# A change to a kernel

A Trainium2 kernel in raw Bass for eight cores. Each change is traced through the code before it is run; then its result is given, and at the end why.

## The inputs

From the reference program:

~~~python
kernel_name = 'mk_xattn_ffn_d4_seqx_r8_2d1d85'
~~~

The reference program's inputs, by name, type and shape, before any split over the cores:

~~~text
x: float32 [16, 64, 512]
ctx_4096: float32 [16, 64, 512]
mask_BxSxS2_ff0: float32 [16, 64, 64]
mask_1x1xSxS2_ff0: float32 [1, 1, 64, 64]
L0_xattn_Wq_w: float32 [512, 512]
L0_xattn_Wq_b: float32 [512]
L0_xattn_Wk_w: float32 [512, 512]
L0_xattn_Wk_b: float32 [512]
L0_xattn_fn_w: float32 [512]
L0_xattn_qn_w: float32 [512]
L0_xattn_kn_w: float32 [512]
L0_ffn_base_W: float32 [512, 512]
L0_ffn_gate_W: float32 [28, 512]
L0_ffn_lora_A: float32 [28, 8, 512]
L0_ffn_lora_B: float32 [28, 512, 8]
L1_xattn_wq: float32 [512, 4096]
L1_xattn_wk: float32 [512, 1024]
L1_xattn_wv: float32 [512, 1024]
L1_xattn_wo: float32 [4096, 512]
L1_ffn_weight_packed: int32 [8192, 16]
L1_ffn_weight_scale: float16 [8192, 1]
L1_ffn_weight_var_mask: bool [8192]
L1_ffn_bias: float32 [512]
L2_xattn_Wq: float32 [4096, 512]
L2_xattn_Wk: float32 [1024, 512]
L2_xattn_Wv: float32 [1024, 512]
L2_xattn_Wo: float32 [512, 4096]
L2_xattn_q_norm_w: float32 [128]
L2_xattn_k_norm_w: float32 [128]
L2_ffn_router_w: float32 [4, 512]
L2_ffn_A: float32 [4, 16, 512]
L2_ffn_B: float32 [4, 512, 16]
L3_xattn_Wq: float32 [512, 4096]
L3_xattn_Wk: float32 [512, 512]
L3_xattn_Wv: float32 [512, 512]
L3_xattn_Wo: float32 [4096, 512]
L3_ffn_W_base: float32 [512, 512]
L3_ffn_b_base: float32 [512]
L3_ffn_A_w: float32 [16, 512]
L3_ffn_B_w: float32 [512, 16]
L3_ffn_router_w: float32 [8, 512]
L3_ffn_cores: float32 [8, 16, 16]
~~~

## The kernel

This version passes the check below. Parts that the changes do not touch are left out, as marked.

~~~python
from contextlib import ExitStack
import concourse.bass as bass
import numpy as np
from concourse import mybir
F32 = mybir.dt.float32
F32R = mybir.dt.float32r
F16 = mybir.dt.float16
I32 = mybir.dt.int32
U32 = mybir.dt.uint32
U8 = mybir.dt.uint8
ALU = mybir.AluOpType
ACT = mybir.ActivationFunctionType
AX_X = mybir.AxisListType.X
P = 128
CORES = 8
B, S, D = 16, 64, 512
BPC = B // CORES
KC = D // P
HD = 128
HEADS = 32
GH = 4
GROUPS = HEADS // GH
NEG = -1.0e30
NKV = 8 * HD
C_BLK, C_COS, C_SIN, C_IOTA, C_END = 0, 128, 256, 384, 416
LAYERS = ("L1", "L2", "L3")
LAG_Q, LAG_S, LAG_P, LAG_O = 1, 2, 3, 4
STEPS = GROUPS + LAG_O
class Ffn:
    def __init__(self, name, phase, base, bias, experts, rank, mix, scale):
        self.name, self.phase, self.base, self.bias, self.experts, self.rank = name, phase, base, bias, experts, rank
        self.mix, self.scale = mix, scale
        self.wide = experts * rank
        self.chunks = 2 if self.wide > P else 1
        self.chunk = self.wide // self.chunks if self.chunks > 1 else P
        self.down = (rank if mix else self.wide) + experts
F0 = Ffn("F0", 1, True, False, 28, 8, False, 2.0)
F1 = Ffn("F1", 3, True, True, 0, 0, False, 1.0)
F2 = Ffn("F2", 5, False, False, 4, 16, False, 4.0)
F3 = Ffn("F3", 7, True, True, 8, 16, True, 2.0)
FFNS = {f.name: f for f in (F0, F1, F2, F3)}
VALUE_STEPS = (1, 2)
def layer_blocks(lay):
    out = []
    for i in range(STEPS):
        if i < GROUPS:
            out.append((lay, "q", i))
        if lay == "L2" and i in VALUE_STEPS:
            out.append(("L2", "v", VALUE_STEPS.index(i)))
        if 0 <= i - LAG_O:
            out.append((lay, "o", i - LAG_O))
    return out
STREAM = [("L0", "k"), ("L0", "q"), ("L1", "k", 0), ("L1", "k", 1), ("L1", "v", 0), ("F0", "base"), ("L1", "v", 1)] + layer_blocks("L1")
STREAM += [("L2", "k", 0), ("F1", "base"), ("L2", "k", 1)] + layer_blocks("L2")
STREAM += [("L3", "k", "ctx"), ("L3", "v", "ctx")] + layer_blocks("L3") + [("F3", "base")]
def weight_of(block):
    return block[:2] if block[2:] in (("ctx",), ("x",)) else block
WEIGHTS = list(dict.fromkeys(weight_of(b_) for b_ in STREAM if b_[0] != "F1"))
F1_BLOCK = STREAM.index(("F1", "base"))
RING, HIGH = 10, 4
ROWS_IN = 6
PLAIN_QUERIES = {"L0": 1, "L1": 4, "L2": 4, "L3": 1}
SPLIT_OUTPUTS = {"L1": (), "L2": (4, 5, 6), "L3": (4, 5, 6, 7)}
def native(block):
    if block[1] == "q":
        return len(block) == 2 or block[2] < PLAIN_QUERIES[block[0]]
    if block[1] == "o":
        return block[2] not in SPLIT_OUTPUTS[block[0]]
    return block[1] == "base" or block[0] in ("L0", "L1")
SPLITTED = [b_ for b_ in STREAM if not native(b_)]
SPLIT_AT = {("L1", i_): ("L1", "q", i_ + 2) for i_ in range(2, 6)}
SPLIT_AT.update({("L2", i_): ("L2", "q", i_ + 4) for i_ in range(4)})
SPLIT_AT.update({("L2", i_): ("L2", "o", i_) for i_ in (4, 5, 6)})
SPLIT_AT.update({("L3", i_): ("L3", "q", i_ + 3) for i_ in range(1, 5)})
SPLIT_AT.update({("L3", i_): ("L3", "o", i_ - 1) for i_ in (5, 6, 7, 8)})
SPLIT_AT.update({("L1", 8): ("L2", "k", 0), ("L1", 9): ("L2", "k", 1), ("L1", 10): ("L2", "v", 0), ("L2", 8): ("L3", "k", "ctx"), ("L2", 9): ("L3", "v", "ctx")})
BLOCK = KC * D
VALUES = [("L2", "v", 0), ("L2", "v", 1)]
DENSE = [b_ for b_ in STREAM if b_[1] in ("k", "q", "v") and b_ not in VALUES]
X_BLOCKS = [("L3", "k", "x"), ("L3", "v", "x")]
DENSE[DENSE.index(("L3", "q", 1)):DENSE.index(("L3", "q", 1))] = X_BLOCKS
GATES = ["F0", "F2", "F3"]
for f_, before_ in (("F0", ("L1", "v", 0)), ("F2", ("L3", "k", "ctx")), ("F3", ("L3", "q", GROUPS - 1))):
    DENSE.insert(DENSE.index(before_) + 1, (f_, "gate"))
SPLIT_PHASES = [2, 4, 6]
TURNS = [("x", 0), ("L0", "k"), ("L0", "q"), ("x", 1), ("L1", "k", 0), ("x", 2), ("L1", "k", 1)]
TURNS += [("L1", "q", g_) for g_ in range(GROUPS)]
TURNS += [("x", 3), ("L2", "k", 0), ("x", 4), ("L2", "k", 1)] + [("L2", "q", g_) for g_ in range(GROUPS)]
TURNS += [("x", 5), ("L3", "k", "ctx"), ("x", 6), ("L3", "q", 0), ("L3", "k", "x")] + [("L3", "q", g_) for g_ in range(1, GROUPS)] + [("x", 7)]
NORMED = [d_ for d_ in DENSE if d_[0] == "L2" and d_[1] in "kq"]
ROWS = [t_ for t_ in TURNS if t_[0] in ("L0", "L1", "L2", "L3")]
ROTATED = [t_ for t_ in ROWS if t_[0] == "L1"]
POOL_ADDS = [("L1", "k", 1)] + [("L1", "q", g_) for g_ in range(LAG_O, GROUPS)]
GROUP_USES = {lay_: [(lay_, g_) for g_ in range(GROUPS)] for lay_ in LAYERS}
SCORES = ["L0"] + GROUP_USES["L1"] + GROUP_USES["L2"] + GROUP_USES["L3"] + ["F3"]
PTURNS = ["L0", "F0"] + GROUP_USES["L1"] + GROUP_USES["L2"] + ["F2"] + GROUP_USES["L3"] + ["F3"]
OUTS = GROUP_USES["L1"] + GROUP_USES["L2"] + GROUP_USES["L3"]
SPLIT_OUTS = [u_ for u_ in OUTS if u_[1] in SPLIT_OUTPUTS[u_[0]]]
SUMS = ["L0", "F0", "L1", "F1", "L2", "F2", "L3", "F3"]
def build(nc, a, out):
    with ExitStack() as ctx:
        def sb(name, cols, dt=F32):
            return ctx.enter_context(nc.sbuf_tensor(name, [P, cols], dt))
        def sem(name):
            return ctx.enter_context(nc.semaphore(name))
        o_banks = ctx.enter_context(nc.psum_tensor("o_banks", [P, 2 * 512], F32))
        bank = [ctx.enter_context(nc.psum_tensor(f"bank{i}", [P, 512], F32)) for i in range(6)]
        dense_bank, turn_bank, score_bank, pt_bank, sum_bank = bank[0:2], bank[2], bank[3], bank[4], bank[5]
        o_by_batch = o_banks[:, :].rearrange("p (b f) -> p b f", b=BPC)[:, :, 0:256]
# ... lines 110 to 113 left out
        for i in range(RING):
            with nc.sbuf_tensor(f"w_ring{i}", [P, BLOCK], F32) as loaded_block:
                ring.append(loaded_block)
            low.append(sb(f"w_low{i}", BLOCK, F32R))
        high = [sb(f"w_high{i}", BLOCK, F32R) for i in range(HIGH)]
        l0_rows = sb("l0_rows", 2 * D)
        c_nat, feat = l0_rows[:, 0:D], l0_rows[:, D:2 * D]
        x32 = c_nat
        gate_w = sb("gate_w", KC * F0.down)
        identity, cst = sb("identity", P), sb("cst", C_END)
        bias_rows = {"F1": sb("bias_F1", D), "F3": sb("bias_F3", D)}
        row_in = bias_rows["F1"][0:ROWS_IN, :]
        cT32 = sb("cT32", KC * P)[:, :].rearrange("p (c r) -> p c r", c=KC)
        m1, m2 = sb("m1", 4 * S), sb("m2", 4 * S)
        with nc.sbuf_tensor("up_F0", [P, 2 * D], F32) as up_f0:
            up = {"F0": up_f0}
        oT_lo = [sb(f"oT_lo{i}", GH * P, F32R)[:, :].rearrange("p (h r) -> p h r", h=GH) for i in range(2)]
        up.update({"F2": sb("up_F2", D), "F3": sb("up_F3", D)})
        cores = sb("cores", P)
        rows = [sb(f"rows{i}", D) for i in range(2)]
        rope_a, rope_b = sb("rope_a", D), sb("rope_b", D)
        squares, bk_row = rope_b, rope_a[:, :]
        kT = [sb(f"kT{i}", NKV) for i in range(2)]
        v = [sb(f"v{i}", NKV) for i in range(2)]
        qT = [sb(f"qT{i}", GH * P) for i in range(2)]
        s_sb = sb("s_sb", 512)
        probs = [sb(f"probs{i}", 512) for i in range(2)]
        pT = [sb(f"pT{i}", 512) for i in range(2)]
        xT32 = probs[0][:, :].rearrange("p (c r) -> p c r", c=KC)
        oT, oT_hi = [], []
        for i in range(2):
            with nc.sbuf_tensor(f"oT{i}", [P, GH * P], F32) as whole_output:
                oT.append(whole_output[:, :].rearrange("p (h r) -> p h r", h=GH))
            oT_hi.append(sb(f"oT_hi{i}", GH * P, F32R)[:, :].rearrange("p (h r) -> p h r", h=GH))
        hm = sb("hm", 2 * P)
        mT = sb("mT", P)
        packed, scale16, mask_words = sb("packed", 2 * D, I32), sb("scale16", 2 * D, F16), sb("mask_words", D // 2, I32)
        nib, scales = up["F0"][:, :].bitcast(I32), l0_rows[:, :]
        mask8 = mask_words[:, :].bitcast(U8)
        small = sb("small", 192)
        idx8 = sb("idx8", 8, U32)
        ident = identity[:, :]
        blk = cst[:, C_BLK:C_BLK + P]
        iota = cst[:, C_IOTA:C_IOTA + 32]
        stats, mv, rstd = small[:, 0:6], small[:, 6:8], small[:, 8:9]
        mx, sm, rc = small[:, 12:16], small[:, 16:20], small[:, 20:24]
        ss, rn = small[:, 24:28], small[:, 28:32]
        feat_ss, feat_r = small[:, 32:33], small[:, 33:34]
        ss0 = {"q": small[:, 34:35], "k": small[:, 35:36]}
        r0 = {"q": small[:, 36:37], "k": small[:, 37:38]}
        eps5, eps6, eps_q = small[:, 9:10], small[:, 10:11], small[:, 11:12]
        qk_w = small[:, 48:52]
        lg, top8, idxf = small[:, 56:88], small[:, 88:96], small[:, 96:98]
        gate_d, gate_e, gate_a, gate_r = [small[:, 98 + i:99 + i] for i in range(4)]
        norm_w, tables = small[:, 162:163], small[:, 164:188]
        fn_t, _, _, qn_t, kn_t, norms = [tables.rearrange("p (c r) -> p r c", r=ROWS_IN)[:, i, :] for i in range(ROWS_IN)]
        gates, gates2 = small[:, 104:132], small[:, 132:160]
        s_x, s_ctx, s_ident, s_cst, s_rows = sem("x_loaded"), sem("ctx_loaded"), sem("ident_loaded"), sem("cst_loaded"), sem("rows_loaded")
        s_up0, s_f1, s_up, s_gate = sem("up_F0_loaded"), sem("f1_loaded"), sem("up_loaded"), sem("gate_loaded")
        s_mask, s_bias = sem("masks_loaded"), [sem("bias_F1_loaded"), sem("bias_F3_loaded")]
        s_out = sem("out_stored")
        loaded = [sem(f"loaded{i}") for i in range(RING)]
        f1_ready = sem("f1_ready")
        w_hi, w_lo = sem("w_hi"), sem("w_lo")
        dense_full, dense_free = sem("dense_full"), [sem(f"dense_free{i}") for i in range(2)]
        rows_ready, turn_full, turn_free = sem("rows_ready"), sem("turn_full"), sem("turn_free")
        ctx_turned, ctx_plain, ctx_hi, ctx_lo, feat_turned = sem("ctx_turned"), sem("ctx_plain"), sem("ctx_hi"), sem("ctx_lo"), sem("feat_turned")
        tables_full, tables_ready = sem("tables_full"), sem("tables_ready")
        rows_spread, bk_copied, k_biased = sem("rows_spread"), sem("bk_copied"), sem("l0_k_biased")
        xn_ready, x_added, sum_full = sem("xn_ready"), sem("x_added"), sem("sum_full")
        s_full, s_free, s_shift, s_exp = sem("scores_full"), sem("scores_free"), sem("scores_shifted"), sem("scores_exp")
# ... lines 185 to 195 left out
        def nth(uses, use):
            return uses.index(use) + 1
        def slot_loads(n):
            return len([m for m in range(n + 1) if m % RING == n % RING and m != F1_BLOCK])
        def at(*block_):
            return STREAM.index(block_)
        def summed(name):
            if name in LAYERS:
                return wo_done, nth(OUTS, (name, GROUPS - 1))
            return sum_full, nth([u for u in SUMS if u not in LAYERS], name)
        def used(n):
            block_ = STREAM[n]
            if block_[2:] == ("ctx",):
                block_ = block_[:2] + ("x",)
            if block_[1] == "o":
                return wo_done, nth(OUTS, (block_[0], block_[2]))
            if block_[1] == "base":
                return summed(block_[0])
            if block_ in VALUES:
                return v_full, nth(VALUES, block_)
            return dense_full, nth(DENSE, block_)
        HALVES = [slice(0, BLOCK // 2), slice(BLOCK // 2, BLOCK)]
        def high_area(n):
            return high[SPLITTED.index(STREAM[n]) % HIGH][:, :]
        def low_area(n):
            return low[n % RING][:, :]
        def by_chunk(area):
            return area.rearrange("p (c n) -> p c n", c=KC)
        def heads(ap):
            return ap.rearrange("p (h d) -> p h d", h=GH)
        def turned(ap):
            return ap.rearrange("p (c r) -> p c r", r=P)
        x_banks = (turn_bank, pt_bank)
        def l3_rows(of):
            return [(b if of == "x" else 1 - b, slice(b * S, (b + 1) * S)) for b in range(BPC)]
        def plain_x_ready(phase, j):
            return (turn_free, nth(TURNS, ("x", phase))) if j else (x_plain, phase + 1)
        spread = {"fn": o_banks[:, D:2 * D], "bk": sum_bank[:, :]}
        def split_in(lay, i):
            return [at(*SPLIT_AT[lay, i])] if (lay, i) in SPLIT_AT else []
        def last_group(lay):
            return lay, GROUPS - 1
        def phase_of(use):
            return SUMS.index(use if use in SUMS else use[0])
        def scored(use):
            return s_full, nth(SCORES, use)
        block = ctx.enter_context(nc.Block())
        @block.sync
        def _(sp):
            sp.dma_start(x[:, :], a["x"]).then_inc(s_x, 16)
            sp.dma_start(c_nat, a["ctx"]).then_inc(s_ctx, 16)
            for n, name in enumerate(STREAM):
                if name == ("L1", "k", 0):
                    sp.dma_start(cst[:, :], a["cst"]).then_inc(s_cst, 16)
                if name == ("F0", "base"):
                    sp.dma_start(gate_w[:, :], a["gF0"]).then_inc(s_gate, 16)
                if name == ("L1", "v", 1):
                    sp.dma_start(up["F0"][0:F0.chunk, :], a["upF0"]).then_inc(s_up0, 16)
                if name == ("L1", "q", 2):
                    sp.dma_start(m1[:, :], a["m1"]).then_inc(s_mask, 16)
# ... lines 256 to 260 left out
                if name == ("L1", "o", 2):
                    sp.dma_start(up["F2"][:, :], a["upF2"]).then_inc(s_up, 16)
                    sp.dma_start(up["F3"][:, :], a["upF3"]).then_inc(s_up, 16)
                    sp.dma_start(cores[:, :], a["cores"]).then_inc(s_up, 16)
                if name in (("L1", "q", 7), ("L3", "q", 4)):
                    f = F2 if name[0] == "L1" else F3
                    sp.wait_ge(dense_full, nth(DENSE, ((F0 if f is F2 else F2).name, "gate")))
                    sp.dma_start(gate_w[:, 0:KC * f.down], a["g" + f.name]).then_inc(s_gate, 16)
                if name == ("L1", "o", 3):
# ... lines 270 to 296 left out
        def _(act):
            def high_half(n, j):
                m = SPLITTED.index(STREAM[n])
                if j == 0:
                    act.wait_ge(loaded[n % RING], 16 * slot_loads(n))
                if j == 0 and m >= HIGH:
                    act.wait_ge(*used(STREAM.index(SPLITTED[m - HIGH])))
                half = HALVES[j]
                nc.scalar.activation(high_area(n)[:, half], ring[n % RING][:, half], ACT.Copy).then_inc(w_hi, 1)
            def high_w(n):
                high_half(n, 0)
                high_half(n, 1)
            steps = [0]
            def chain(ins):
                steps[0] += 1
                ins.then_inc(act_step, 1)
                act.wait_ge(act_step, steps[0])
            def root(dst, src, scale, eps, done):
                chain(nc.scalar.activation(dst, src, ACT.Ln, scale=scale, bias=eps))
                nc.scalar.activation(dst, dst, ACT.Exp, scale=-0.5).then_inc(done, 1)
            def norm_x(phase):
                act.wait_ge(var_x, phase + 1)
                root(rstd, mv[:, 1:2], 1.0, eps5, root_x)
            def norm_heads(use):
                act.wait_ge(var_heads, nth(NORMED, use))
                root(rn, ss, 1.0 / HD, eps5, root_heads)
            def by_half(area, j):
                return area[:, j * 2:j * 2 + 2, :]
            def x_turned(phase, j):
                if j == 0:
                    act.wait_ge(x_half, phase + 1)
                else:
                    act.wait_ge(turn_full, nth(TURNS, ("x", phase)))
                return turned(x_banks[j][:, 0:2 * P])
            def high_x(phase):
                act.wait_ge(*plain_x_ready(phase, 1))
                nc.scalar.activation(xT[0], turned(x32), ACT.Copy).then_inc(x_hi, 1)
            def plain_x(phase):
                for j in range(2):
                    src = x_turned(phase, j)
                    dst = xT32 if phase == 0 else turned(x32)
                    nc.scalar.activation(by_half(dst, j), src, ACT.Copy).then_inc(turn_free if j else x_plain, 1)
            def copy_turned(use, dst, src, scale=1.0):
                act.wait_ge(turn_full, nth(TURNS, use))
                nc.scalar.activation(dst, src, ACT.Copy, scale=scale).then_inc(turn_free, 1)
            def turned_keys(lay, j):
                use = (lay, "k", j)
                src = heads(turn_bank[:, :])
                if lay != "L3":
                    if lay == "L2":
                        act.wait_ge(norm_ready, 1)
                    copy_turned(use, heads(kT[LAYERS.index(lay)][:, j * D:(j + 1) * D]), src, norm_w if lay == "L2" else 1.0)
                    return
                act.wait_ge(*scored(last_group("L1")))
                act.wait_ge(turn_full, nth(TURNS, use))
                dst = kT[0][:, :].rearrange("p (h b k) -> p h b k", h=4, b=BPC)
                for i, (b, place) in enumerate(l3_rows(j)):
                    ins = nc.scalar.activation(dst[:, :, b, place], src[:, :, i * S:(i + 1) * S], ACT.Copy, scale=float(HD) ** -0.5)
# ... lines 355 to 371 left out
            def square_heads(use):
                n = DENSE.index(use)
                act.wait_ge(dense_full, n + 1)
                act.wait_ge(rows_ready, ROWS.index(use))
                nc.scalar.activation(squares[:, :], dense_bank[n % 2][:, :], ACT.Square).then_inc(squared, 1)
            def exp_scores(use, width, scale, total=None):
                act.wait_ge(s_shift, nth(SCORES, use))
                sv = s_sb[:, 0:width]
                if use[0] == "L3":
                    for j in range(4):
                        part = slice(j * P, (j + 1) * P)
                        ins = nc.scalar.activation(s_sb[:, part], score_bank[:, part], ACT.Exp, bias=mx[:, j:j + 1], accum_out=sm[:, j:j + 1])
                    ins.then_inc(s_exp, 1)
                elif total is None:
                    nc.scalar.activation(sv, sv, ACT.Exp, scale=scale).then_inc(s_exp, 1)
                else:
                    nc.scalar.activation(sv, sv, ACT.Exp, scale=scale, accum_out=total).then_inc(s_exp, 1)
            def copy_probs(use, width=512, rows_=P, scale=1.0):
                n = PTURNS.index(use)
                act.wait_ge(pt_full, n + 1)
                if n >= 2 and PTURNS[n - 2] in OUTS:
                    act.wait_ge(o_full, nth(OUTS, PTURNS[n - 2]))
                elif n >= 2:
                    act.wait_ge(*summed(PTURNS[n - 2]))
                nc.scalar.activation(pT[n % 2][0:rows_, 0:width], pt_bank[0:rows_, 0:width], ACT.Copy, scale=scale).then_inc(pt_ready, 1)
            def copy_o(use):
                n = OUTS.index(use)
                act.wait_ge(o_full, n + 1)
                if n >= 2:
                    act.wait_ge(wo_done, n - 1)
                dst = (oT_hi if use in SPLIT_OUTS else oT)[n % 2].rearrange("p h (b r) -> p b h r", b=BPC)
                nc.scalar.activation(dst, o_by_batch.rearrange("p b (h r) -> p b h r", h=GH), ACT.Copy).then_inc(o_copied, 1)
# ... lines 404 to 420 left out
            def l0_rows_of(j):
                return rows[ROWS.index(("L0", j)) % 2][:, :]
# ... lines 423 to 441 left out
            def ffn(f, between=None):
                act.wait_ge(gate_in, ("F0", "F2", "F3").index(f.name) + 1)
                if f.mix:
                    nc.scalar.activation(gates[:, 0:f.experts], gates[:, 0:f.experts], ACT.Exp, accum_out=gate_a).then_inc(gate_out, 1)
                else:
                    nc.scalar.activation(gate_e, gate_d, ACT.Exp).then_inc(gate_out, 1)
                if between:
                    between()
                copy_probs(f.name, f.chunks * P, f.chunk, 1.0 if f.mix else f.scale)
                if f.mix:
                    act.wait_ge(s_full, nth(SCORES, f.name))
                    nc.scalar.activation(mT[:, :], score_bank[:, 0:P], ACT.Copy, scale=f.scale).then_inc(mx_ready, 1)
            def copy_queries(use):
                n = OUTS.index(use)
                if n >= 2:
                    act.wait_ge(*scored(OUTS[n - 2]))
                copy_turned((use[0], "q", use[1]), qT[n % 2][:, :].rearrange("p (b h r) -> p h b r", b=BPC, h=GH),
                            turn_bank[:, :].rearrange("p (h b r) -> p h b r", h=GH, b=BPC))
# ... lines 460 to 565 left out
        def _(dve):
            steps = [0]
            def mark(ins):
                steps[0] += 1
                ins.then_inc(dve_step, 1)
                return steps[0]
            def chain(ins):
                dve.wait_ge(dve_step, mark(ins))
            def low_w(n):
                m = SPLITTED.index(STREAM[n])
                dve.wait_ge(w_hi, 2 * m + 2)
                nc.vector.tensor_tensor(low_area(n), ring[n % RING][:, :], high_area(n).bitcast(F32), ALU.subtract).then_inc(w_lo, 1)
            def low_x(phase):
                dve.wait_ge(x_hi, SPLIT_PHASES.index(phase) + 1)
                nc.vector.tensor_tensor(xT[1], turned(x32), xT[0].bitcast(F32), ALU.subtract).then_inc(x_lo, 1)
            def layer_norm(phase, between=None):
                chain(nc.vector.bn_stats(stats, x[:, :]))
                nc.vector.bn_aggr(mv, stats).then_inc(var_x, 1)
                if between:
                    between()
                dve.wait_ge(root_x, phase + 1)
                if phase >= 1:
                    dve.wait_ge(turn_full, nth(TURNS, ("x", phase - 1)))
                nc.vector.tensor_scalar(xn[:, :], x[:, :], mv[:, 0:1], rstd, ALU.subtract, ALU.mult).then_inc(xn_ready, 1)
            def add_sum(name, biases=0):
                if biases:
                    dve.wait_ge(bias_added, biases)
                dve.wait_ge(*summed(name))
                nc.vector.tensor_tensor(x[:, :], sum_bank[:, :], x[:, :], ALU.add).then_inc(x_added, 1)
                dve.wait_ge(x_added, nth(SUMS, name))
            def rows_of(use):
                n = ROWS.index(use)
                if n >= 1:
                    dve.wait_ge(rows_ready, n)
                if n >= 2:
                    dve.wait_ge(turn_full, nth(TURNS, ROWS[n - 2]))
                return rows[n % 2][:, :]
# ... lines 603 to 619 left out
            def norm_heads(use):
                n = DENSE.index(use)
                dst = rows_of(use)
                dve.wait_ge(squared, 3 + nth(NORMED, use))
                nc.vector.tensor_reduce(ss, heads(squares[:, :]), AX_X, ALU.add).then_inc(var_heads, 1)
                dve.wait_ge(root_heads, nth(NORMED, use))
                nc.vector.tensor_tensor(heads(dst), heads(dense_bank[n % 2][:, :]), rn.unsqueeze(2).to_broadcast([P, GH, HD]), ALU.mult)\
                    .then_inc(rows_ready, 1)
                dve.wait_ge(rows_ready, nth(ROWS, use))
                dve.sem_inc(dense_free[n % 2], 1)
            def copy_rows(use):
                n = DENSE.index(use)
                dst = rows_of(use)
                dve.wait_ge(dense_full, n + 1)
                nc.vector.tensor_copy(dst, dense_bank[n % 2][:, :]).then_inc(rows_ready, 1)
                dve.wait_ge(rows_ready, nth(ROWS, use))
                dve.sem_inc(dense_free[n % 2], 1)
            def take_rows(use):
                {"L1": rope, "L2": norm_heads, "L3": copy_rows}[use[0]](use)
            def gates_top2(f, bank_):
                e, w = f.experts, f.wide
                if e < 8:
                    chain(nc.vector.memset(lg[:, e:8], -3.0e38))
# ... lines 643 to 650 left out
                first = mark(nc.vector.tensor_scalar(gates[:, 0:e], iota[:, 0:e], idxf[:, 0:1], None, ALU.is_equal))
                dve.wait_ge(gate_out, 1 + ("F0", "F2").index(f.name))
                total = mark(nc.vector.tensor_scalar(gate_a, gate_e, 1.0, None, ALU.add))
                second = mark(nc.vector.tensor_scalar(gates2[:, 0:e], iota[:, 0:e], idxf[:, 1:2], gate_e, ALU.is_equal, ALU.mult))
# ... lines 655 to 659 left out
            def gates_all(f, bank_):
                e, r = f.experts, f.rank
                chain(nc.vector.tensor_reduce(gate_d, bank_[:, r:r + e], AX_X, ALU.max))
                nc.vector.tensor_scalar(gates[:, 0:e], bank_[:, r:r + e], gate_d, None, ALU.subtract).then_inc(gate_in, 1)
                dve.wait_ge(gate_out, 3)
                chain(nc.vector.reciprocal(gate_r, gate_a))
                return bank_[:, 0:r].unsqueeze(1).to_broadcast([P, e, r])
            def middle(f):
                n = DENSE.index((f.name, "gate"))
                dve.wait_ge(dense_full, n + 1)
                dve.wait_ge(zeroed, 1)
                h = (gates_all if f.mix else gates_top2)(f, dense_bank[n % 2])
                e = f.experts
                nc.vector.scalar_tensor_tensor(out=hm[:, 0:f.wide].rearrange("p (e r) -> p e r", e=e), in0=h, scalar=gate_r,
                                               in1=gates[:, 0:e].unsqueeze(2).to_broadcast([P, e, f.rank]),
                                               op0=ALU.mult, op1=ALU.mult).then_inc(p_ready, 1)
                dve.wait_ge(p_ready, nth(PTURNS, f.name))
                dve.sem_inc(dense_free[n % 2], 1)
            def f1_nibbles(part):
                if part:
                    chain(nc.vector.tensor_scalar(packed[:, :], packed[:, :], 15, None, ALU.bitwise_and))
                else:
                    chain(nc.vector.tensor_scalar(nib, packed[:, :], 4, 15, ALU.logical_shift_right, ALU.bitwise_and))
            def f1_scales(part):
                if part:
                    chain(nc.vector.tensor_tensor(scales, scale16[:, :], scales, ALU.mult))
                else:
                    dve.wait_ge(s_f1, 3 * 16)
                    chain(nc.vector.tensor_scalar(scales, mask8, 0.5, 0.5, ALU.mult, ALU.add))
            def f1_weight(half):
                dve.wait_ge(*used(F1_BLOCK - RING))
                dst = ring[F1_BLOCK % RING][:, HALVES[half]].rearrange("p (s n) -> p s n", s=2)
                of_half = slice(half * D, (half + 1) * D)
                for part, src in enumerate((packed[:, :], nib)):
                    nc.vector.scalar_tensor_tensor(out=dst[:, part, :], in0=src[:, of_half], scalar=-8.0, in1=scales[:, of_half],
                                                   op0=ALU.add, op1=ALU.mult).then_inc(f1_ready, 1)
            dve.wait_ge(s_x, 16)
# ... lines 697 to 737 left out
            def attend(lay):
                wide = lay == "L3"
                w = P if wide else S
                sv = s_sb[:, 0:4 * w].rearrange("p (j k) -> p j k", j=4)
                def shift_scores(use):
                    dve.wait_ge(p_ready, PTURNS.index(use))
                    dve.wait_ge(s_full, nth(SCORES, use))
                    src = score_bank[:, 0:4 * w].rearrange("p (j k) -> p j k", j=4)
                    if not wide:
                        m = m1 if lay == "L1" else m2
                        nc.vector.scalar_tensor_tensor(out=s_sb[:, 0:4 * w], in0=score_bank[:, 0:4 * w], scalar=float(HD) ** -0.5, in1=m[:, :],
                                                       op0=ALU.mult, op1=ALU.add).then_inc(s_free, 1)
                        dve.wait_ge(s_free, nth(SCORES, use))
                        src = sv
                    if wide:
                        nc.vector.tensor_reduce(mx, src, AX_X, ALU.max, negate=True).then_inc(s_shift, 1)
                        return
                    chain(nc.vector.tensor_reduce(mx, src, AX_X, ALU.max))
                    nc.vector.tensor_tensor(sv, src, mx.unsqueeze(2).to_broadcast([P, 4, w]), ALU.subtract).then_inc(s_shift, 1)
                def low_o(use):
                    n = OUTS.index(use)
                    dve.wait_ge(o_copied, n + 1)
                    hi, lo = [o[n % 2].rearrange("p h (b r) -> p b h r", b=BPC) for o in (oT_hi, oT_lo)]
                    nc.vector.tensor_tensor(lo, o_by_batch.rearrange("p b (h r) -> p b h r", h=GH), hi.bitcast(F32), ALU.subtract).then_inc(o_lo, 1)
                def probabilities(use):
                    dve.wait_ge(s_exp, nth(SCORES, use))
                    if not wide:
                        chain(nc.vector.tensor_reduce(sm, sv, AX_X, ALU.add))
                    chain(nc.vector.reciprocal(rc, sm))
                    n = OUTS.index(use)
                    if n >= 2:
                        dve.wait_ge(pt_full, nth(PTURNS, OUTS[n - 2]))
                    dst = probs[n % 2][:, 0:4 * w].rearrange("p (j k) -> p j k", j=4)
                    nc.vector.tensor_tensor(dst, sv, rc.unsqueeze(2).to_broadcast([P, 4, w]), ALU.mult).then_inc(p_ready, 1)
                for i in range(STEPS):
                    lead = i < (LAG_O if lay == "L2" else 2)
                    if lay != "L1" and LAG_O <= i:
                        if LAG_O < i < GROUPS:
                            for n in split_in(lay, i - 1):
                                low_w(n)
                        if i <= GROUPS:
                            shift_scores((lay, i - LAG_S))
                            if i < GROUPS:
                                take_rows((lay, "q", i))
                            probabilities((lay, i - LAG_S))
                        if i + 1 - LAG_O in SPLIT_OUTPUTS[lay]:
                            low_o((lay, i + 1 - LAG_O))
                        if i == GROUPS:
                            shift_scores((lay, i + 1 - LAG_S))
                            probabilities((lay, i + 1 - LAG_S))
                        if i >= GROUPS:
                            for n in split_in(lay, i - 1):
                                low_w(n)
                        continue
                    if 0 <= i - LAG_S < GROUPS and not (lay == "L2" and i < LAG_O):
                        shift_scores((lay, i - LAG_S))
                    if wide and i == 0:
                        low_x(6)
                    if i < GROUPS:
                        take_rows((lay, "q", i))
                    if i == 1 and not wide:
                        low_x({"L1": 2, "L2": 4}[lay])
                    if lead and lay == "L1" or wide and i == 1:
                        for n in split_in(lay, i):
                            low_w(n)
                    if wide and i == 0:
                        low_w(at("L3", "q", 1))
                        take_rows(("L3", "k", "x"))
                        low_w(at("L3", "q", 2))
                        n = DENSE.index(("L3", "v", "x"))
                        dve.wait_ge(dense_full, n + 1)
                        for b, place in l3_rows("x"):
                            ins = nc.vector.tensor_copy(v[0][place, b * D:(b + 1) * D], dense_bank[n % 2][place, :])
                        ins.then_inc(dense_free[n % 2], 1)
                        low_w(at("L3", "q", 3))
                    if 0 <= i - LAG_S < GROUPS:
                        probabilities((lay, i - LAG_S))
                    if lay == "L1" and LAG_S <= i < GROUPS or wide and LAG_S <= i < LAG_O:
                        for n in split_in(lay, i):
                            low_w(n)
                    if lead and lay == "L2":
                        if LAG_S - 1 <= i < LAG_O - 1:
                            shift_scores((lay, i + 1 - LAG_S))
                        for n in split_in(lay, i):
                            low_w(n)
                    if lay == "L1" and i in (8, 9):
                        f1_weight(i - 8)
                    if i >= GROUPS:
                        for n in split_in(lay, i):
                            low_w(n)
                    if lay == "L1" and i in (4, 5):
                        f1_scales(i - 4)
                    if lay == "L1" and i in (6, 7):
                        f1_nibbles(i - 6)
            middle(F0)
            add_sum("F0")
            layer_norm(2)
            dve.wait_ge(s_mask, 2 * 16)
            attend("L1")
            add_sum("L1")
            layer_norm(3)
            take_rows(("L2", "k", 0))
            add_sum("F1", 1)
            layer_norm(4)
            take_rows(("L2", "k", 1))
            low_w(at("L2", "v", 1))
            attend("L2")
            add_sum("L2")
            layer_norm(5)
            take_rows(("L3", "k", "ctx"))
            middle(F2)
            add_sum("F2")
            layer_norm(6)
            attend("L3")
            add_sum("L3")
            layer_norm(7)
            middle(F3)
            add_sum("F3", 2)
        @block.tensor
        def _(pe):
            def stream(dst, n, lhs, first, last, high=None, low=None, between={}):
                whi, wlo = by_chunk(high_area(n)), by_chunk(low_area(n))
                m = SPLITTED.index(STREAM[n])
                def high_low():
                    for c in range(KC):
                        if c == 0:
                            pe.wait_ge(w_lo, m + 1)
                        yield nc.tensor.matmul(dst, lhs(c)[0], wlo[:, c, :], start=False, stop=last and not low and c == KC - 1)
                def low_high():
                    for c in range(KC):
                        if low:
                            low(c)
                        yield nc.tensor.matmul(dst, lhs(c)[1], whi[:, c, :], start=False, stop=last and bool(low) and c == KC - 1)
                for c in range(KC):
                    if c % 2 == 0:
                        pe.wait_ge(w_hi, 2 * m + c // 2 + 1)
                    if high:
                        high(c)
                    nc.tensor.matmul(dst, lhs(c)[0], whi[:, c, :], start=first and c == 0, stop=False)
                def both():
                    yield from high_low() if low else low_high()
                    yield from low_high() if low else high_low()
# ... lines 880 to 883 left out
            def stream_raw(dst, n, lhs, first, last, between={}, ready=None):
                w = by_chunk(ring[n % RING][:, :])
                pe.wait_ge(*((f1_ready, 4) if n == F1_BLOCK else (loaded[n % RING], 16 * slot_loads(n))))
                for c in range(KC):
                    if ready:
                        ready(c)
                    ins = nc.tensor.matmul(dst, lhs(c), w[:, c, :], start=first and c == 0, stop=last and c == KC - 1)
                    if c in between:
                        between[c]()
                return ins
            def high_of(phase):
                return lambda c: c == 0 and pe.wait_ge(x_hi, SPLIT_PHASES.index(phase) + 1)
            def low_of(phase):
                return lambda c: c == 0 and pe.wait_ge(x_lo, SPLIT_PHASES.index(phase) + 1)
            def x_rows(c):
                return [p[:, c, :] for p in xT]
            def ctx_rows(c):
                return [p[:, c, :] for p in cT]
            def plain_of(phase):
                def wait(c):
                    if c % 2 == 0:
                        pe.wait_ge(*plain_x_ready(phase, c // 2))
                return wait
            def bank_free(use):
                n = DENSE.index(use)
                if n >= 2:
                    pe.wait_ge(dense_free[n % 2], (n - 2) // 2 + 1)
                return dense_bank[n % 2][:, :]
            def dense_ctx(use, between={}):
                stream_raw(bank_free(use), at(*use), lambda c: cT32[:, c, :], True, True, between).then_inc(dense_full, 1)
            def dense_x(use, phase, between={}):
                stream_raw(bank_free(use), at(*use), lambda c: x32[:, c * P:(c + 1) * P], True, True, between, plain_of(phase)).then_inc(dense_full, 1)
            def dense(use, lhs, phase=None, between={}):
                n = DENSE.index(use)
                w = at(*(use[:2] + ("ctx",) if use in X_BLOCKS else use))
                bank_free(use)
                waits = (high_of(phase), low_of(phase)) if phase is not None else (None, None)
                stream(dense_bank[n % 2][:, :], w, lhs, True, True, *waits, between).then_inc(dense_full, 1)
            def values_ctx(j):
                if j == 0:
                    pe.wait_ge(o_copied, nth(OUTS, last_group("L1")))
                stream(o_banks[:, j * D:(j + 1) * D], at(*VALUES[j]), ctx_rows, True, True).then_inc(v_full, 1)
            def gate(f):
                n = DENSE.index((f.name, "gate"))
                pe.wait_ge(s_gate, 16 * nth(GATES, f.name))
                pe.wait_ge(dense_free[n % 2], (n - 2) // 2 + 1)
                for c in range(KC):
                    plain_of(f.phase)(c)
                    ins = nc.tensor.matmul(dense_bank[n % 2][:, 0:f.down], x32[:, c * P:(c + 1) * P], gate_w[:, c * f.down:(c + 1) * f.down],
                                           start=c == 0, stop=c == KC - 1)
                ins.then_inc(dense_full, 1)
# ... lines 935 to 950 left out
            def turn_ctx():
                for c in range(KC):
                    ins = nc.tensor.transpose(o_banks[:, c * P:(c + 1) * P], c_nat[:, c * P:(c + 1) * P], ident)
                ins.then_inc(ctx_turned, 1)
            def spread_row(i, dst, stop=True):
                return nc.tensor.matmul(dst, ident[0:ROWS_IN, i:i + 1].to_broadcast([ROWS_IN, P]), row_in, start=True, stop=stop)
            def turn_tables():
                for c in range(KC):
                    ins = nc.tensor.transpose(score_bank[:, c * ROWS_IN:(c + 1) * ROWS_IN], row_in[:, c * P:(c + 1) * P], ident[0:ROWS_IN, 0:ROWS_IN])
                ins.then_inc(tables_full, 1)
            def turn_x(phase):
                if phase:
                    pe.wait_ge(pt_ready, max([0] + [nth(PTURNS, u) for u in PTURNS if phase_of(u) < phase]))
                pe.wait_ge(xn_ready, phase + 1)
                turn(("x", phase), xn[:, :], phase == F1.phase)
            def turn_rows(use):
                pe.wait_ge(rows_ready, nth(ROWS, use))
                turn(use, rows[ROWS.index(use) % 2][:, :])
            def base(f, last, between={}):
                return stream_raw(sum_bank[:, :], at(f.name, "base"), lambda c: x32[:, c * P:(c + 1) * P], True, last, between, plain_of(f.phase))
            def turn_middle(f):
                n = PTURNS.index(f.name)
                pe.wait_ge(p_ready, n + 1)
                pe.wait_ge(pt_ready, n)
                for c in range(f.chunks):
                    ins = nc.tensor.transpose(pt_bank[0:f.chunk, c * P:(c + 1) * P], hm[:, c * f.chunk:(c + 1) * f.chunk], ident)
                ins.then_inc(pt_full, 1)
            def mix(f):
                n = PTURNS.index(f.name)
                pe.wait_ge(s_up, 3 * 16)
                pe.wait_ge(pt_ready, n + 1)
                nc.tensor.matmul(score_bank[:, 0:P], cores[:, :], pT[n % 2][:, 0:P], start=True, stop=True).then_inc(s_full, 1)
            def experts_up(f):
                n = PTURNS.index(f.name)
                pe.wait_ge(*((s_up0, 16) if f is F0 else (s_up, 3 * 16)))
                pe.wait_ge(pt_ready, n + 1)
                if f.mix:
                    pe.wait_ge(mx_ready, 1)
                mid = mT if f.mix else pT[n % 2]
                for c in range(f.chunks):
                    ins = nc.tensor.matmul(sum_bank[:, :], mid[0:f.chunk, c * P:(c + 1) * P], up[f.name][0:f.chunk, c * D:(c + 1) * D],
                                           start=not f.base and c == 0, stop=c == f.chunks - 1)
                ins.then_inc(sum_full, 1)
            def keep_clock(times):
                for _ in range(times):
                    nc.tensor.matmul(score_bank[:, :], cT[0][:, 0, :], cT[0].rearrange("p c r -> p (c r)"), start=True, stop=True)
# ... lines 997 to 1005 left out
            pe.wait_ge(feat_turned, 1)
            stream_raw(k_bank, at("L0", "k"), lambda c: oT[0][:, c, :], True, True).then_inc(dense_full, 1)
            spread_row(2, q_bank, False).then_inc(rows_spread, 1)
            stream_raw(q_bank, at("L0", "q"), lambda c: xT32[:, c, :], False, True, ready=plain_of(0)).then_inc(dense_full, 1)
            turn_rows(("L0", "k"))
            pe.wait_ge(ctx_plain, 1)
            def scores_l0():
                pe.wait_ge(turn_free, nth(TURNS, ("L0", "q")))
                for c in range(KC):
                    ins = nc.tensor.matmul(score_bank[:, 0:P], qT[0][:, c * P:(c + 1) * P], qT[1][:, c * P:(c + 1) * P],
                                           start=c == 0, stop=c == KC - 1)
                ins.then_inc(s_full, 1)
            dense_ctx(("L1", "k", 0), {0: lambda: turn_rows(("L0", "q")), 2: scores_l0})
            def turn_l0():
                pe.wait_ge(p_ready, 1)
                nc.tensor.transpose(pt_bank[:, 0:P], s_sb[:, 0:P], ident).then_inc(pt_full, 1)
            def attended_l0():
                pe.wait_ge(pt_ready, 1)
                pe.wait_ge(feat_ready, 1)
                nc.tensor.matmul(sum_bank[:, :], pT[0][:, 0:P], feat, start=True, stop=True).then_inc(sum_full, 1)
            dense_ctx(("L1", "k", 1), {1: turn_l0, 2: attended_l0})
            dense_ctx(("L1", "v", 0), {2: lambda: turn_x(1)})
            gate(F0)
            turn_rows(("L1", "k", 0))
            pe.wait_ge(x_added, 1)
            base(F0, False, {2: lambda: turn_middle(F0)})
            experts_up(F0)
            dense_ctx(("L1", "v", 1))
            turn_x(2)
            pe.wait_ge(ctx_lo, 1)
            def attend(lay):
                wide = lay == "L3"
                w = P if wide else S
                phase = {"L1": 2, "L2": 4, "L3": 6}[lay]
                for i in range(STEPS):
                    def scores(g):
                        use = (lay, g)
                        keys = "x" if wide else 0 if g < GROUPS // 2 else 1
                        pe.wait_ge(turn_free, max(nth(TURNS, u) for u in ((lay, "q", g), (lay, "k", keys))))
                        q = qT[OUTS.index(use) % 2]
                        if wide:
                            pe.wait_ge(s_exp, SCORES.index(use))
                            for j in range(4):
                                at = (g // 2) * 2 * P + (j // 2) * P
                                for h in range(2):
                                    ins_ = nc.tensor.matmul(score_bank[h * S:(h + 1) * S, j * P:(j + 1) * P], q[:, j * P + h * S:j * P + (h + 1) * S],
                                                           kT[0][:, at:at + P], start=True, stop=True)
                            ins_.then_inc(s_full, 1)
                        else:
                            pe.wait_ge(s_free, SCORES.index(use))
                            for j in range(4):
                                b = 1 - j % 2
                                at, of_q = g * P + (1 - b) * S, b * 256 + (j // 2) * P
                                for h in range(2):
                                    ins_ = nc.tensor.matmul(score_bank[h * S:(h + 1) * S, j * S:(j + 1) * S], q[:, of_q + h * S:of_q + (h + 1) * S],
                                                           kT[LAYERS.index(lay)][:, at:at + S], start=True, stop=True)
                            ins_.then_inc(s_full, 1)
                    def output(g):
# ... lines 1064 to 1071 left out
                        for b in range(BPC):
                            keys = slice(0, P) if wide else slice((1 - b) * S, (2 - b) * S)
                            of_b = v[0][:, b * D + (g // 2) * HD:][:, 0:HD] if wide else v[LAYERS.index(lay)][keys, g * HD:(g + 1) * HD]
                            ins_ = nc.tensor.matmul(o_by_batch[:, b, :], of_b, p_[keys, b * 256:(b + 1) * 256] if wide else p_[keys, 0:256],
                                                    start=True, stop=True)
                        ins_.then_inc(o_full, 1)
                    def turn_probs(g):
                        n = PTURNS.index((lay, g))
                        slot = OUTS.index((lay, g)) % 2
                        pe.wait_ge(p_ready, n + 1)
                        pe.wait_ge(pt_ready, n)
                        for j in range(4 if wide else 2):
                            ins_ = nc.tensor.transpose(pt_bank[:, j * P:(j + 1) * P], probs[slot][:, j * P:(j + 1) * P], ident)
                        ins_.then_inc(pt_full, 1)
# ... lines 1086 to 1116 left out
                        def next_parts():
                            output(g + 1)
                            if i < GROUPS + LAG_S - 1:
                                scores(i + 1 - LAG_S)
# ... lines 1121 to 1157 left out
def kernel(**inputs):
# ... lines 1159 to 1161 left out
    def by_input(m):
        return m.reshape(KC, P, m.shape[1]).transpose(1, 0, 2).reshape(P, KC * m.shape[1])
    def pad(m, n):
        out = np.zeros((n,) + m.shape[1:], m.dtype)
        out[:m.shape[0]] = m
        return out
# ... lines 1168 to 1177 left out
    for lay, (q, o, k, v) in by_layer.items():
# ... lines 1179 to 1190 left out
    cst[:, C_COS:C_COS + HD] = np.tile(np.concatenate([np.cos(ang), np.cos(ang)], axis=1), (BPC, 1))
    cst[:, C_SIN:C_SIN + HD] = np.tile(np.concatenate([-np.sin(ang), np.sin(ang)], axis=1), (BPC, 1))
# ... lines 1193 to 1199 left out
    shared = {
# ... lines 1201 to 1207 left out
        "m2": np.tile(m2, (2, 4)),
# ... lines 1209 to 1219 left out
    for core in range(CORES):
        own = slice(core * BPC, (core + 1) * BPC)
        m1 = np.tile(f["mask_BxSxS2_ff0"][own][::-1].transpose(1, 0, 2).reshape(S, BPC * S), (2, 2))
# ... lines 1223 to 1226 left out
    aps = {k: nc.dram_tensor(f"in_{k}", v.shape, mybir.dt.from_np(v.dtype), kind="ExternalInput").ap() for k, v in maps[0].items()}
    out = nc.dram_tensor("out_x", (P, D), F32, kind="ExternalOutput").ap()
# ... lines 1229 to 1232 left out
~~~

## The check

Each version is built for the chip and then run in the instruction-level simulator with its race detector on. The run must end, and the outputs must be finite and agree with the reference within bounds. A version can fail by a data race, a semaphore race, a deadlock, NaN or inf, wrong values, a read of memory that it has not written, or a refusal by the build. The simulator fills memory that was never written with NaN and refuses most reads of bytes that still belong to an earlier tile.

## Change 1, to the kernel above

~~~diff
--- before.py
+++ after.py
@@ -60,7 +60,7 @@
 RING, HIGH = 10, 4
 ROWS_IN = 6
 PLAIN_QUERIES = {"L0": 1, "L1": 4, "L2": 4, "L3": 1}
-SPLIT_OUTPUTS = {"L1": (), "L2": (4, 5, 6), "L3": (4, 5, 6, 7)}
+SPLIT_OUTPUTS = {"L1": (4, 5, 6), "L2": (4, 5, 6), "L3": (4, 5, 6, 7)}
 def native(block):
     if block[1] == "q":
         return len(block) == 2 or block[2] < PLAIN_QUERIES[block[0]]
@@ -73,7 +73,8 @@
 SPLIT_AT.update({("L2", i_): ("L2", "o", i_) for i_ in (4, 5, 6)})
 SPLIT_AT.update({("L3", i_): ("L3", "q", i_ + 3) for i_ in range(1, 5)})
 SPLIT_AT.update({("L3", i_): ("L3", "o", i_ - 1) for i_ in (5, 6, 7, 8)})
-SPLIT_AT.update({("L1", 8): ("L2", "k", 0), ("L1", 9): ("L2", "k", 1), ("L1", 10): ("L2", "v", 0), ("L2", 8): ("L3", "k", "ctx"), ("L2", 9): ("L3", "v", "ctx")})
+SPLIT_AT.update({("L1", g_ + 2): ("L1", "o", g_) for g_ in (4, 5, 6)})
+SPLIT_AT.update({("L1", 9): ("L2", "k", 0), ("L1", 10): ("L2", "k", 1), ("L1", 11): ("L2", "v", 0), ("L2", 8): ("L3", "k", "ctx"), ("L2", 9): ("L3", "v", "ctx")})
 BLOCK = KC * D
 VALUES = [("L2", "v", 0), ("L2", "v", 1)]
 DENSE = [b_ for b_ in STREAM if b_[1] in ("k", "q", "v") and b_ not in VALUES]
@@ -148,7 +149,7 @@
         hm = sb("hm", 2 * P)
         mT = sb("mT", P)
         packed, scale16, mask_words = sb("packed", 2 * D, I32), sb("scale16", 2 * D, F16), sb("mask_words", D // 2, I32)
-        nib, scales = up["F0"][:, :].bitcast(I32), l0_rows[:, :]
+        nib, scales = kT[1][:, :].bitcast(I32), l0_rows[:, :]
         mask8 = mask_words[:, :].bitcast(U8)
         small = sb("small", 192)
         idx8 = sb("idx8", 8, U32)
@@ -810,9 +811,11 @@
                             ins = nc.vector.tensor_copy(v[0][place, b * D:(b + 1) * D], dense_bank[n % 2][place, :])
                         ins.then_inc(dense_free[n % 2], 1)
                         low_w(at("L3", "q", 3))
+                    if lay == "L1" and i == GROUPS:
+                        low_w(at("L1", "o", 5))
                     if 0 <= i - LAG_S < GROUPS:
                         probabilities((lay, i - LAG_S))
-                    if lay == "L1" and LAG_S <= i < GROUPS or wide and LAG_S <= i < LAG_O:
+                    if lay == "L1" and LAG_S <= i < GROUPS - 1 or wide and LAG_S <= i < LAG_O:
                         for n in split_in(lay, i):
                             low_w(n)
                     if lead and lay == "L2":
@@ -822,13 +825,15 @@
                             low_w(n)
                     if lay == "L1" and i in (8, 9):
                         f1_weight(i - 8)
-                    if i >= GROUPS:
+                        low_o((lay, i + 1 - LAG_O))
                         for n in split_in(lay, i):
                             low_w(n)
                     if lay == "L1" and i in (4, 5):
                         f1_scales(i - 4)
                     if lay == "L1" and i in (6, 7):
                         f1_nibbles(i - 6)
+                    if lay == "L1" and i == GROUPS - 1:
+                        low_o((lay, 4))
             middle(F0)
             add_sum("F0")
             layer_norm(2)
@@ -836,9 +841,11 @@
             attend("L1")
             add_sum("L1")
             layer_norm(3)
+            low_w(at("L2", "k", 1))
             take_rows(("L2", "k", 0))
             add_sum("F1", 1)
             layer_norm(4)
+            low_w(at("L2", "v", 0))
             take_rows(("L2", "k", 1))
             low_w(at("L2", "v", 1))
             attend("L2")
~~~

### Trace

1. Hunks in order.
 - `SPLIT_OUTPUTS["L1"]` becomes (4, 5, 6). It feeds `native`, `SPLITTED`, `SPLIT_OUTS`, the choice `oT_hi` or `oT` in `copy_o`, and the `w_hi`, `w_lo`, `o_lo` counts.
 - `SPLIT_AT`: L1 steps 6, 7, 8 name o4, o5, o6. L2 k0, k1, v0 move to steps 9, 10, 11.
 - `nib` moves from `up["F0"]` to `kT[1]`.
 - DVE attend: `low_w(o5)` at i=8, the general L1 split range ends at 6, and the `i >= GROUPS` block becomes part of the (8, 9) block with a `low_o`. `low_o((lay, 4))` is added at i=7.
 - DVE main: `low_w` of L2 k1 after `layer_norm(3)`, and of L2 v0 after `layer_norm(4)`.

2. Split numbering. L1 blocks occupy STREAM 7 to 22, with o4, o5, o6 at 19, 20, 21. L2 k0 is 23, F1 base 24, L2 k1 25, v0 28 and v1 30.
 `SPLITTED` begins q4, q5, q6, q7 (m=0..3), o4, o5, o6 (4..6), L2 k0 (7), k1 (8), v0 (9), v1 (10).
 `low_w` waits `w_hi` 2m+2, and PE waits `w_lo` m+1, so DVE must issue in this order.

3. DVE order by hand. i=0,1: `split_in` is empty. i=2..5: q4 to q7. i=6: o4, since 6 < GROUPS-1. i=7: excluded. i=8: explicit o5, then o6 from `split_in("L1", 8)`. i=9: L2 k0. i=10,11: no `low_w`.
 Then k1, v0 and v1 follow in the main sequence. The order is exactly m=0..10, with nothing skipped or doubled. Were L2 and L3 using the removed `i >= GROUPS` block? For them `if lay != "L1" and LAG_O <= i` ends in `continue`, so it was reachable only in L1.

4. High areas. `high_half` waits `used(SPLITTED[m - HIGH])`. o4 waits L1 q4's `dense_full`, o5 waits q5, o6 waits q6 and L2 k0 waits q7. k1 then waits `wo_done` 5, v0 waits 6 and v1 waits 7. All precede the new user in stream order, so no backward dependency appears. PE finishing a block also implies that its `w_lo` was met, so DVE's read of `high` is over.
 The ACT loop that calls `high_w` is left out (partly left out: `attend`). Whether it visits steps 6, 7 and 11 cannot be read; nothing is charged to it.

5. Does `low_o` in L1 overwrite live bytes? `up_F0` is released at the end of its `with`, and the two `oT_lo` tensors of 512 columns come next, filling its 1024 columns.
 The old `nib` lived there until `f1_weight(1)` at i=9, while `low_o(4)` writes `oT_lo[0]` at i=7. That would have destroyed it, and the move to `kT[1]` removes the clash.
 PE's reads of `up["F0"]` by `experts_up(F0)` are over: DVE passed `add_sum("F0")`, which waits `sum_full`.

6. Is `kT[1]` free? Its shape is [P, NKV] = 1024 fp32, the same as `packed`, so the I32 bitcast fits. L1 reads `kT[LAYERS.index(lay)]`, which is `kT[0]`. L2's keys go to `kT[1]` in `turned_keys`, which waits `turn_full` for ("L2","k",0).
 That transpose waits `rows_ready`, raised by DVE's `take_rows(("L2","k",0))`, issued after both `f1_weight` calls. The Trainium skill's PSUM page says the VectorE queue is strict FIFO, and its VectorE page has a next operation that is held start after the pipe empties. Its warning there concerns a read after a write without a wait; here the old access is a read, and layer_norm's waits on other engines lie between.
 The write of `nib` at i=6 is inside `chain`, so `f1_weight` reads finished data. The new name is written at i=6 before its first read at i=8.

7. `low_o` reuse of slots. L1 use 4 is n=4, slot 0. `copy_o` waits `wo_done` n-1 = 3, so uses 0 to 2 are projected before `oT_hi[0]` is rewritten. Use 6 waits `wo_done` 5, so PE's reads of use 4 from both `oT_hi[0]` and `oT_lo[0]` are over before `o_copied` 7 lets `low_o(6)` write.
 Operands are legal: one PSUM input, one SBUF input, SBUF output, on VectorE.

8. `o_banks`. `low_o` reads after ACT by `o_copied`, so those two do not collide. PE's next `output` must wait for `o_lo`; the head of `output` is left out. `SPLIT_OUTS` and `nth` counts are derived, with L1 now first in that list, and `low_o` runs 4, 5, 6 in that order.
 `values_ctx(0)` waits only `o_copied` 8. Use 7 is not split, so no later `low_o` of L1 reads the banks behind that wait.

9. Deadlock, i=7. `low_o(4)` needs `o_copied` 5. Output 4 needs probabilities 4, done at DVE i=6. Shift 5 and probabilities 5 are already issued ahead of `low_o(4)`. The L2 branch takes use 4 at i=7 as well, from `i + 1 - LAG_O`.
 i=8: shift 6 has released `s_free` before `low_w(o5)`, which waits `w_hi` 12. Probabilities 6 follow, then `f1_weight(0)`, waiting `used(14)` = `wo_done` 2 (o1), long met. `low_o(5)` needs output 5, which `next_parts` places in PE step 8 beside projection 4. That projection needs o4's low half (i=6) and `low_o(4)` (i=7).
 i=9: `low_o(6)` needs output 6 in step 9, beside projection 5; its o5 and `low_o(5)` were issued at i=8. No cycle is visible.

10. The later lows. PE's o6 has its low at i=8, and L2 k0 at i=9. k1's low now follows `layer_norm(3)`, which needs L1's sum and ACT's root, neither depending on L2 k1's low half. Its wait is `w_hi` 18.
 v0's low follows `layer_norm(4)`, which needs F1's sum. STREAM places v0 in L2 step 1, after F1 base, and DVE issues it before `attend("L2")`. The PE call site is left out, but the load order agrees.
 v1 comes directly after k1's rows, in order.

11. Ring slots. o4, o5, o6 occupy slots 9, 0, 1. `low_area` shares its bytes with the loaded block, so `low_w` subtracts in place, after both high halves by `w_hi`. A split block leaves the raw fp32 form, and `native` now returns False for exactly these three. The F1 slot is 4, untouched. SBUF allocation does not grow.

12. Weighing. Every renumbered count follows step 3, and the one overwritten buffer was moved away. The riskiest new access is `nib` in `kT[1]` against ACT's L2 key write, closed by `pe.wait_ge(rows_ready, nth(ROWS, use))` after DVE's reads. The residual risk lies in the unseen ACT loop and the head of `output`. No printed line gives a failure, so a pass is forecast.

Verdict before the run: it passes the check (chance of passing: 77 in 100).

### Result

The version passed the check. It also gave the right result on a Trainium2 chip.

## Why change 1 passed

A near version read memory that it had not written, or went out of bounds:

~~~text
RuntimeError: Attempt to read data for sbuf tensor up_F0 (id: 45) accessed memory that's potentially conflicting with
  - oT_lo0 (line 104, 
~~~

From that version to this one:

~~~diff
--- before.py
+++ after.py
@@ -150,5 +150,5 @@
         mT = sb("mT", P)
         packed, scale16, mask_words = sb("packed", 2 * D, I32), sb("scale16", 2 * D, F16), sb("mask_words", D // 2, I32)
-        nib, scales = up["F0"][:, :].bitcast(I32), l0_rows[:, :]
+        nib, scales = kT[1][:, :].bitcast(I32), l0_rows[:, :]
         mask8 = mask_words[:, :].bitcast(U8)
         small = sb("small", 192)
~~~

The change gives L1 split outputs, `"L1": (4, 5, 6)`, so `low_o` now writes `oT_lo` during L1. Those two 512-column tensors are allocated after the `with` that releases `up_F0`, and fill its 1024 columns. In the passing kernel L1 had no split outputs, so the first `low_o` came in L2, after `f1_weight` had finished with `nib`.

Here `low_o((lay, 4))` writes `oT_lo[0]` at i=7, whereas `f1_weight(0)` reads nibble columns 0 to 511 at i=8. The near version kept `nib` in `up["F0"]`, and its message reports a read of `up_F0` conflicting with `oT_lo0`. The message does not name the reading instruction; by the code's order it is `f1_weight(0)`, the first read of `nib` after that write.

The line that keeps the change right is `nib, scales = kT[1][:, :].bitcast(I32), l0_rows[:, :]`. `kT[1]` also has 1024 four-byte columns, L1 reads only `kT[0]`, and ACT's first L2 key write waits for a transpose behind `rows_ready`. DVE raises that count after both `f1_weight` calls. The deciding rule, that most reads under an old name are refused once a later tensor has written its bytes and the old name has not been written again, comes from the message and the check's statement (which words it for an earlier tile); the overlap comes from the code.

The trace in hindsight. Step 5 decided it: it found the overlap of `up_F0` with `oT_lo` and the i=7 write ahead of the remaining nibble reads; the near run confirms that clash. Step 6 closed the new home with the `rows_ready` wait. Recounted: o4 to o6 are m=4 to 6 in ring slots 9, 0 and 1; o5 waits `w_hi` 12, k1 waits 18, and `used(14)` is `wo_done` 2. Steps 8 and 9 rested partly on the unseen head and call sites of `output`, and step 4 on the unseen ACT loop. The pass settles those for the simulated run, and the chip result was also right.

To carry over. When a change makes a tensor written earlier than before, find every released tensor whose bytes it occupies and check that no read under the old name follows the new write unless the old name has been written again in between, as `oT` is after `oT_hi`. When an operand is moved to avoid this, trace the next writer of its new home to a wait behind the operand's last read.
